# A change to a kernel

A Trainium2 kernel in Tile. Each change is traced through the code before it is run; then its result is given, and at the end why.

## The inputs

The reference program's inputs, by name, type and shape:

~~~text
x: float32 [384, 1024]
src: int32 [12672]
dst: int32 [12672]
edge_type_5: int32 [12672]
edge_type_6: int32 [12672]
L0_gnn_edge_type_weights: float32 [4]
L0_gnn_wq: float32 [1024, 1024]
L0_gnn_bq: float32 [1024]
L0_gnn_wk: float32 [1024, 1024]
L0_gnn_bk: float32 [1024]
L0_gnn_wv: float32 [1024, 1024]
L0_gnn_bv: float32 [1024]
L0_gnn_wiq: float32 [1024, 1024]
L0_gnn_biq: float32 [1024]
L0_gnn_wik: float32 [1024, 1024]
L0_gnn_bik: float32 [1024]
L0_gnn_wiv: float32 [1024, 1024]
L0_gnn_biv: float32 [1024]
L0_gnn_wo: float32 [1024, 1024]
L0_gnn_bo: float32 [1024]
L1_gnn_w_in: float32 [1024, 768]
L1_gnn_b_in: float32 [768]
L1_gnn_basis: float32 [2, 4, 768, 768]
L1_gnn_comp: float32 [2, 6, 4]
L1_gnn_root: float32 [2, 768, 768]
L1_gnn_conv_bias: float32 [2, 768]
L1_gnn_bn_gamma: float32 [2, 768]
L1_gnn_bn_beta: float32 [2, 768]
L1_gnn_w_out: float32 [768, 1024]
L1_gnn_b_out: float32 [1024]
L1_gnn_ln_gamma: float32 [1024]
L1_gnn_ln_beta: float32 [1024]
~~~

## The kernel

This version passes the check below. Parts that the changes do not touch are left out, as marked.

~~~python
import math
from contextlib import ExitStack
import numpy as np
import concourse.bass as bass
import concourse.tile as tile
from concourse import mybir
from concourse._compat import with_exitstack
F32 = mybir.dt.float32
F16 = mybir.dt.float16
BF16 = mybir.dt.bfloat16
I32 = mybir.dt.int32
AF = mybir.ActivationFunctionType
ALU = mybir.AluOpType
P = 128
N = 384
NT = N // P
E = 12672
EC = E // P
D = 1024
KD = D // P
H = 16
HD = D // H
DC = 768
KC = DC // P
HC = DC // 2
HN = N // 2
R = 6
B = 4
L = 2
LN_EPS = 1e-5
BN_EPS = 1e-5
NEG = -1e30
MT = 4
PER = 27
PAD = MT * PER
DEALT = 7
PIECES = (0, 1, 3, 6, 9, 12, 15, 18, 21, 24, PER)
MCELLS, ACELLS = N * N, N * R * N
BQ, BK, BV, BIQ, BIK, BIV, B_IN, CB, GAM, BET, NCOL = 0, 8, 16, 24, 32, 40, 48, 54, 66, 78, 90
R_BO, R_BOUT, R_LNG, R_LNB = range(4)
@with_exitstack
def gnn_kernel(ctx: ExitStack, tc: tile.TileContext, out, x, edges, chunks, cols, rows, small,
               wq, wk, wv, wiq, wik, wiv, wo, w_in, basis, root, w_out):
    nc = tc.nc
    PSUM = bass.MemoryType.PSUM
    ctx.enter_context(tc.manual_schedule(engines={mybir.EngineType.PE, mybir.EngineType.Pool, mybir.EngineType.SP,
                                                  mybir.EngineType.DVE}))
    const = ctx.enter_context(tc.tile_pool(name="const", bufs=1))
    wpool = ctx.enter_context(tc.tile_pool(name="wpool", bufs=5))
    keep = ctx.enter_context(tc.tile_pool(name="keep", bufs=1))
    tiny = ctx.enter_context(tc.tile_pool(name="tiny", bufs=4))
    tables = ctx.enter_context(tc.tile_pool(name="tables", bufs=1, space=bass.MemoryType.DRAM))
    psum = ctx.enter_context(tc.tile_pool(name="psum", bufs=1, space=PSUM))
    ring = list(range(8))
    def bank(i, name):
        return psum.tile([P, 512], F32, tag=f"bank{i}", name=name)
    def next_bank(name, among=range(8)):
        i = next(i for i in ring if i in among)
        ring.remove(i)
        ring.append(i)
        return bank(i, name)
    def wload(src, name):
        w = wpool.tile([P, *src.shape[1:]], F32, tag="w", name=name)
        nc.sync.dma_start(w, src)
        return w
    turn = [0]
    def evacuate(dst, src, bias=None, relu=False):
        turn[0] ^= 1
        if turn[0]:
            if relu:
                nc.scalar.activation(dst, src, AF.Relu, bias=0.0 if bias is None else bias)
            elif bias is not None:
                nc.scalar.activation(dst, src, AF.Identity, bias=bias)
            else:
                nc.scalar.copy(dst, src)
        elif relu:
            if bias is None:
                nc.vector.tensor_scalar(dst, src, 0.0, None, ALU.max)
            else:
                nc.vector.tensor_scalar(dst, src, bias, 0.0, ALU.add, ALU.max)
        elif bias is not None:
            nc.vector.tensor_scalar(dst, src, bias, None, ALU.add)
        else:
            nc.vector.tensor_copy(dst, src)
    x_sb = keep.tile([P, NT, D], F32, name="x_sb")
    for t in range(NT):
        nc.sync.dma_start(x_sb[:, t, :], x[t * P:(t + 1) * P, :])
    nat = const.tile([EC, 3, P], I32, name="nat")
    nc.sync.dma_start(nat, chunks)
    cell_n = const.tile([EC, P], F32, name="cell_n")
    keys_n = const.tile([EC, P], I32, name="keys_n")
    cols_sb = const.tile([P, NCOL], F32, name="cols_sb")
    nc.scalar.dma_start(cols_sb, cols)
    small_sb = const.tile([P, 52], F32, name="small_sb")
    jp = const.tile([P, P], I32, name="jp")
    nc.gpsimd.iota(jp, pattern=[[1, P]], base=0, channel_multiplier=-1)
    ident = const.tile([P, P], F32, name="ident")
    nc.vector.tensor_scalar(ident, jp, 0.0, None, ALU.is_equal)
    ones = const.tile([P, P], F32, name="ones")
    nc.gpsimd.memset(ones, 1.0)
    hT = keep.tile([P, KD, N], F32, tag="hT", name="hT")
    ps = next_bank("ps_warm")
    for _ in range(22):
        nc.tensor.matmul(ps[:, :P], ones, ones, start=True, stop=True)
    mask8 = keep.tile([P, NT, N], F32, tag="mask8", name="mask8")
    def row_sums(src, n=2):
        st = tiny.tile([P, 4, 6], F32, tag="st", name="st")[:, :n, :]
        for j in range(n):
            nc.vector.bn_stats(st[:, j, :], src(j))
        return st
    def row_spread(st):
        mv = tiny.tile([P, 2], F32, tag="mv", name="mv")
        nc.vector.bn_aggr(mv, st.rearrange("p a b -> p (a b)"))
        sd = tiny.tile([P, 1], F32, tag="sd", name="sd")
        nc.vector.tensor_scalar(sd, mv[:, 1:2], LN_EPS, None, ALU.add)
        nc.scalar.activation(sd, sd, AF.Sqrt)
        return mv, sd
    def spread_of_x(t):
        return row_spread(row_sums(lambda j: x_sb[:, t, j * 512:(j + 1) * 512]))
    def norm(t, h, mv, sd, parts=1):
        nc.vector.reciprocal(sd, sd)
        for cs in np.split(np.arange(D), parts):
            cs = slice(cs[0], cs[-1] + 1)
            nc.vector.tensor_scalar(h[:, cs], x_sb[:, t, cs], mv[:, 0:1], sd, ALU.subtract, ALU.mult)
    def relu_T(dst, t, h, turns=(None, None)):
        for k in range(0, KD, 4):
            ps = next_bank("ps_h")
            for j in range(4):
                nc.tensor.transpose(ps[:, j * P:(j + 1) * P], h[:, (k + j) * P:(k + j + 1) * P], ident)
            if turns[k // 4] is not None:
                turn[0] = turns[k // 4]
            evacuate(dst[:, k:k + 4, t * P:(t + 1) * P], ps.rearrange("p (k n) -> p k n", k=4), relu=True)
    mtab = [tables.tile([MCELLS + P, 1], F32, name=f"mtab{i}") for i in range(MT)]
    atab = [tables.tile([ACELLS + P, 1], F32, name=f"atab{i}") for i in range(2)]
    keys_d = tables.tile([PAD, P], I32, name="keys_d")
    def edge_steps(ep, none, zero):
        edges_i = ep.tile([P, 4, EC], I32, name="edges_i")
        nc.sync.dma_start(edges_i, edges)
        nc.sync.dma_start(small_sb, small.to_broadcast([P, 52]))
        def clear_mask(i):
            nc.sync.dma_start(mtab[i][:MCELLS, :].rearrange("(p f) o -> p (f o)", p=P), none)
        clear_mask(0)
        clear_mask(1)
        yield
        own = ep.tile([P, 2, PAD], F32, name="own")
        sr = ep.tile([P, EC], F32, name="sr")
        key = ep.tile([P, EC], F32, name="key")
# ... lines 148 to 151 left out
        part = ep.tile([P, 1], F32, name="part")
        nc.vector.tensor_scalar(part, jp[:, 0:1], -1.0, None, ALU.mult)
        away = ep.tile([P, 2, PAD], F32, name="away")
# ... lines 155 to 157 left out
        later = ep.tile([P, P], F32, name="later")
        nc.vector.tensor_scalar(later, jp, 0.0, None, ALU.is_gt)
        weigh = ep.tile([P, P], F32, name="weigh")
        nc.vector.tensor_scalar(weigh, later, 1023.0, 1.0, ALU.mult, ALU.add)
        sp = ep.tile([P, 3, 4], F32, name="sp")
# ... lines 163 to 165 left out
        nc.scalar.activation(sp[:, 0, :], sp[:, 0, :], AF.Ln)
        nc.vector.scalar_tensor_tensor(sp[:, 1, :], small_sb[:, 0:4], 0.0, sp[:, 0, :], ALU.max, ALU.add)
        nc.vector.tensor_scalar(sp[:, 2, :], sp[:, 1, :], 8.0, None, ALU.mult)
        code = ep.tile([P, EC], I32, name="code")
        nc.vector.tensor_scalar(code, edges_i[:, 2, :], 3.0, None, ALU.add)
        nc.vector.tensor_scalar(code, code, 3, None, ALU.bitwise_and)
        pick = ep.tile([P, EC], F32, name="pick")
        m_val = const.tile([P, EC], F32, name="m_val")
# ... lines 174 to 177 left out
        count = const.tile([P, 2, PAD], F32, name="count")
        at = const.tile([P, 2, PAD], I32, name="at")
        def tables_in(r):
            return MT if r < EC - (MT - 1) * PER else MT - 1
        def find_cells(p):
            r0, r1 = PIECES[p:p + 2]
            nt = tables_in(r0)
            keys, cells = [ep.tile([P, MT * 3, P], I32, tag=tag, name=tag, bufs=bufs)[:, :nt * (r1 - r0)]
# ... lines 186 to 190 left out
            def rounds(v):
                return v.rearrange("p (j c) -> p j c", j=MT)[:, :nt, r0:r1]
            def find(i, row, mine, times, least):
                for n in range(nt * (r1 - r0)):
                    c = n // (r1 - r0) * PER + r0 + n % (r1 - r0)
                    same = ep.tile([P, P], F32, tag="same", name="same", bufs=2)
                    nc.vector.scalar_tensor_tensor(same, row[:, n, :], mine[:, c:c + 1], times,
                                                   ALU.is_equal, ALU.mult, accum_out=count[:, i, c:c + 1])
                off = ep.tile([P, MT, 3], F32, tag="off", name="off", bufs=2)[:, :nt, :r1 - r0]
                nc.vector.scalar_tensor_tensor(off, rounds(count[:, i, :]), least, rounds(away[:, i, :]),
                                               ALU.is_ge, ALU.mult)
                nc.vector.tensor_tensor(rounds(at[:, i, :]), off, rounds(own[:, i, :]), ALU.add)
            find(0, cells, own[:, 0, :], later, 1.0)
            return lambda: find(1, keys, key, weigh, 1024.0)
        def put_mask(c):
            nc.gpsimd.indirect_dma_start(mtab[c // PER][:, :], bass.IndirectOffsetOnAxis(at[:, 0, c:c + 1], 0),
                                         m_val[:, c:c + 1], None)
        def put_count():
            i, c = next(counts)
            nc.gpsimd.indirect_dma_start(atab[0 if i < 18 - DEALT else i % 2][:, :],
                                         bass.IndirectOffsetOnAxis(at[:, 1, c:c + 1], 0),
                                         count[:, 1, c:c + 1], None, compute_op=ALU.add)
        def clear(i, r):
            nc.sync.dma_start(atab[i][:ACELLS, :].rearrange("(r p f) o -> r p (f o)", p=P, r=R)[r], zero)
        counts = enumerate(j * PER + r for r in range(PER) for j in range(tables_in(r)))
        def put_rounds(p):
            for r in range(*PIECES[p:p + 2]):
                for j in range(tables_in(r)):
                    put_mask(j * PER + r)
                if r >= DEALT:
                    put_count()
# ... lines 222 to 230 left out
        for step in range(2, 21):
            yield
            if step in (5, 9, 13, 16, 18, 19, 20):
                rest.pop(0)()
            for i in {5: (0,), 6: (1,), 7: (2, 3), 8: (4, 5)}.get(step, (step - 4,) if 10 <= step < 16 else ()):
                clear(i // R, i % R)
            if step in (3, 6, 8, 10, 12, 14, 17):
                rest.append(find_cells(max(3, step // 2 + 1)))
            for p in {8: (3,), 9: (4,), 10: (5,), 11: (6,), 16: (7, 8), 17: (9,)}.get(step, ()):
                put_rounds(p)
        yield
        for i in range(EC - PER + DEALT):
            put_count()
            if i == 1:
                V = [mask8] + [ep.tile([P, NT, N], F32, tag=f"V{j}", name=f"V{j}") for j in range(1, MT)]
                for v, tab in zip(V, mtab):
                    nc.gpsimd.dma_start(v, tab[:MCELLS, :].rearrange("(t p d) o -> p t (d o)", p=P, t=NT))
                for j, v in enumerate(V[1:]):
                    if j == 1:
                        yield
                    given = ep.tile([P, NT, N], F32, tag="given", name="given")
                    nc.vector.tensor_scalar(given, v, 4.0 * NEG, None, ALU.is_gt)
                    nc.vector.copy_predicated(mask8, given.bitcast(I32), v)
                for n in range(NT):
                    blk = mask8[:, n, n * P:(n + 1) * P]
                    bare = ep.tile([P, P], F32, tag="bare", name="bare", bufs=2)
                    nc.vector.scalar_tensor_tensor(bare, blk, 4.0 * NEG, ident, ALU.is_lt, ALU.mult)
                    nc.vector.copy_predicated(blk, bare.bitcast(I32), sp[:, 2, 3:4].to_broadcast([P, P]))
    A = None
    def mix(l, r, At, bs=range(B)):
        for b in bs:
            w = small_sb[:, 4 + (l * R + r) * B + b:][:, :1]
            if r == 0:
                nc.scalar.activation(At[:, b], A[:, r], AF.Identity, scale=w)
            else:
                nc.vector.scalar_tensor_tensor(At[:, b], A[:, r], w, At[:, b], ALU.mult, ALU.add)
    sums = {}
    def add_up(r):
        sums[r] = late.tile([P, N], F32, tag="sum", name="sum", bufs=4)
        nc.gpsimd.tensor_tensor(sums[r], A[:, r, 0, :], A[:, r, 1, :], ALU.add)
        nc.gpsimd.tensor_tensor(sums[r], sums[r], A[:, r, 2, :], ALU.add)
    def share(r):
        ps = next_bank("ps_cnt", ring[1:])
        nc.tensor.matmul(ps[:, :N], ones, sums[r], start=True, stop=True)
        rn = late.tile([P, N], F32, tag="rn", name="rn", bufs=2)
        nc.vector.tensor_scalar(rn, ps[:, :N], 1.0, None, ALU.max)
        nc.vector.reciprocal(rn, rn)
        nc.vector.tensor_tensor(A[:, r], A[:, r], rn[:, None, :].to_broadcast([P, NT, N]), ALU.mult)
        if r + 4 < R:
            add_up(r + 4)
    with ExitStack() as inner:
        ap = inner.enter_context(tc.tile_pool(name="attn", bufs=2))
        def act_tile(name):
            return ap.tile([P, KD, N], F32, tag="T", name=name, bufs=4)
        def quarter(X, i, j):
            return X[:, i * 4:i * 4 + 4, j * HN:(j + 1) * HN]
        def node_sum(T, i, X, dst):
            a, b = {1: (quarter(X, 0, 1), quarter(X, 0, 0)), 2: (quarter(X, 1, 1), T.get(1)),
                    3: (quarter(X, 1, 1), quarter(X, 0, 1)), 4: (quarter(X, 1, 0), T.get(2))}[i]
            nc.vector.tensor_tensor(dst, a, b, ALU.subtract)
            T[i] = dst
        def output_sums(a, S):
            for i, x, y, op in ((0, a[1][0], a[1][1], ALU.add), (1, S[:, 0], a[0][0], ALU.subtract),
                                (2, a[0][0], a[1][0], ALU.subtract), (3, a[0][1], S[:, 1], ALU.subtract)):
                nc.vector.tensor_tensor(S[:, i], x, y, op)
            return S
        def multiply(ps, a, b, start=False):
            for k in range(4):
                nc.tensor.matmul(ps, a[:, k, :], b[:, k, :], start=start and k == 0, stop=(k == 3),
                                 skip_group_check=not start)
        def open_banks(name):
            pb, pc, pa = [next_bank(name)[:, :HN] for _ in range(3)]
            return pa, pb, pc
        def project(w, src, bias, name, on_part=None, on_start=None):
            dst = act_tile(name)
            for part in range(4):
                wt_ = wload(w[part], f"w_{name}")
                ps = [next_bank(f"ps_{name}") for _ in range(2)]
                cuts = (slice(0, HN), slice(HN, N)) if src is hT and part == 0 else (slice(0, N),)
                for c in cuts:
                    for o in range(2):
# ... lines 312 to 317 left out
                for o in range(2):
                    oc = part * 2 + o
                    nc.scalar.activation(dst[:, oc, :], ps[o][:, :N], AF.Identity,
                                         bias=cols_sb[:, bias + oc:bias + oc + 1])
                fill(1)
                if on_part:
                    on_part(part, dst)
            return dst
        def fill(n):
            for _ in range(n):
                if next(steps, "end") == "end":
                    break
        boB = ap.tile([P, D], F32, name="boB", bufs=1)
        with tc.tile_pool(name="edge", bufs=1, side="right") as ep:
            none = ep.tile([P, NT * N], F32, tag="V1", name="none")
            nc.gpsimd.memset(none, 8.0 * NEG)
            zero = ep.tile([P, NT * N], F32, tag="V2", name="zero")
            nc.gpsimd.memset(zero, 0.0)
            xn = ap.tile([P, NT, D], F32, tag="T", name="xn", bufs=4)
            with tc.manual_schedule(engines={mybir.EngineType.Activation}):
                def norm_on_act(t, mv, sd):
                    nc.vector.reciprocal(sd, sd)
                    off = tiny.tile([P, 1], F32, tag="off1", name="off1")
                    nc.vector.scalar_tensor_tensor(off, mv[:, 0:1], -1.0, sd, ALU.mult, ALU.mult)
                    nc.scalar.activation(xn[:, t, :], x_sb[:, t, :], AF.Identity, bias=off, scale=sd)
                half = lambda t: lambda j: x_sb[:, t, j * 512:(j + 1) * 512]
                norm_on_act(0, *row_spread(row_sums(half(0))))
                ms1 = row_spread(row_sums(half(1)))
# ... lines 346 to 348 left out
                nc.vector.scalar_tensor_tensor(keys_n, cell_n, 8.0, nat[:, 2, :], ALU.mult, ALU.add)
                nc.gpsimd.dma_start(keys_d[:EC], keys_n)
                ms2 = row_spread(st2)
                relu_T(hT, 0, xn[:, 0, :], (0, 0))
# ... lines 353 to 355 left out
            def last_chunk():
                with tc.manual_schedule(engines={mybir.EngineType.Activation}):
                    relu_T(hT, 2, xn[:, 2, :], (1, 0))
            T = {}
            def sum_tile(i):
                return ep.tile([P, 4, HN], F32, tag=f"T{i}", name="T")
            plan = [(*i, part) for i in (("q2", wiq, BIQ), ("k", wk, BK), ("k2", wik, BIK), ("v", wv, BV)) for part in range(4)]
            loaded, S = [], []
            def prepare():
                name, w, _, part = plan[len(loaded)]
                wt_ = wload(w[part], f"w_{name}")
                loaded.append([[wt_[:, i * 4:i * 4 + 4, o * P:(o + 1) * P] for i in range(2)] for o in range(2)])
                S.append(output_sums(loaded[-1], ep.tile([P, 4, 4, P], F32, tag="S", name="S", bufs=2)))
            def sums_of_q(part, q):
                if part == 3:
                    prepare()
                for i in {2: (1,), 3: (2, 3, 4)}.get(part, ()):
                    node_sum(T, i, q, sum_tile(i))
            q = project(wq, hT, BQ, "q", sums_of_q, on_start=last_chunk)
            ctx.enter_context(tc.manual_schedule(engines={mybir.EngineType.Activation}))
            made = {}
            rest = lambda: None
            for n, (name, w, bias, part) in enumerate(plan):
                src = {"q2": q, "k2": made.get("k")}.get(name, hT)
                if part == 0:
# ... lines 381 to 383 left out
                if n == 6:
                    nc.sync.dma_start(boB, rows[R_BO:R_BO + 1, :].to_broadcast([P, D]))
                fill(1 + (n == 15))
                a, s = loaded[n], S[n]
                pa, pb, pc = open_banks(f"ps_{name}")
                quads = [[dst[:, 2 * part + o, j * HN:(j + 1) * HN] for j in range(2)] for o in range(2)]
                bs = [cols_sb[:, bias + 2 * part + o:][:, :1] for o in range(2)]
                multiply(pa, a[0][0], quarter(src, 0, 0), True)
                multiply(pc, s[:, 0], T[1], True)
                nc.scalar.activation(quads[0][0], pa, AF.Identity, bias=bs[0])
                nc.scalar.activation(quads[1][1], pc, AF.Identity, bias=bs[1])
                rest()
                multiply(pa, s[:, 1], T[2])
                nc.scalar.activation(quads[0][1], pa, AF.Identity, bias=bs[0])
                multiply(pb, a[0][1], quarter(src, 1, 0), True)
                nc.vector.tensor_tensor(quads[0][0], quads[0][0], pb, ALU.add)
                ends = part == 3 and name != "v"
                follow = dst if name == "k" else hT
                if ends:
                    node_sum(T, 1, follow, sum_tile(1))
# ... lines 404 to 407 left out
                if ends:
                    node_sum(T, 2, follow, sum_tile(2))
                    node_sum(T, 3, follow, sum_tile(3))
                def rest(pa=pa, a=a, t=T[4], out=quads[1][0], b=bs[1], follow=follow if ends else None):
                    multiply(pa, a[1][1], t)
                    nc.scalar.activation(out, pa, AF.Identity, bias=b)
                    if follow is not None:
                        node_sum(T, 4, follow, sum_tile(4))
                if name == "v" and part < NT:
# ... lines 417 to 420 left out
            def va(i, j):
                return v[:, j * 4:j * 4 + 4, i * P:(i + 1) * P]
            def vb(half, i, j):
                return wv2[half][i][:, :, j * 256:(j + 1) * 256]
            VS = [sum_tile(i).rearrange("p k n -> p (k n)")[:, :512].rearrange("p (k n) -> p k n", k=4)
# ... lines 426 to 429 left out
            def output_weights(half):
                if half:
                    T1, T2, T3, T4 = [t[:, i] for t in [ep.tile([P, 2, 4, 256], F32, tag="S", name="T", bufs=2)
                                                        for _ in range(2)] for i in range(2)]
                else:
                    T1, T2, T3, T4 = [ep.tile([P, 4, 256], F32, tag=tag, name="T", bufs=bufs)
                                      for tag, bufs in (("keys", 3),) * 3 + (("cells", 1),)]
                for dst, a, b in ((T1, vb(half, 0, 1), vb(half, 0, 0)), (T2, vb(half, 1, 1), T1),
                                  (T3, vb(half, 1, 1), vb(half, 0, 1)), (T4, vb(half, 1, 0), T2)):
                    nc.vector.tensor_tensor(dst, a, b, ALU.subtract)
                return T1, T2, T3, T4
            v2 = ap.tile([P, NT, D], F32, tag="T", name="v2", bufs=4)
            VT = [output_weights(half) for half in range(2)]
            vbanks = [[bank(i, "ps_v2") for i in range(3)], [next_bank("ps_v2", (4, 5, 6, 7)) for _ in range(3)]]
            def v_out(half, i, j):
                c = half * 512 + j * 256
                return v2[:, i, c:c + 256]
            def second_v(half):
                ps = next_bank("ps_v2", (4, 5, 6, 7))
                for k in range(KD):
                    nc.tensor.matmul(ps, v[:, k, 2 * P:], wv2[half][k // 4][:, k % 4, :],
                                     start=(k == 0), stop=(k == KD - 1))
                return lambda: nc.scalar.copy(v2[:, 2, half * 512:(half + 1) * 512], ps)
            def add_out(half, i, j, ps):
                nc.vector.tensor_tensor(v_out(half, i, j), v_out(half, i, j), ps, ALU.add)
            def v_products(half):
                pa, pb, pc = [ps[:, :256] for ps in vbanks[half]]
                T1, T2, T3, T4 = VT[half]
                multiply(pa, va(0, 0), vb(half, 0, 0), True)
                nc.scalar.copy(v_out(half, 0, 0), pa)
                yield
                multiply(pb, va(0, 1), vb(half, 1, 0), True)
                add_out(half, 0, 0, pb)
                yield
                multiply(pc, VS[0], T1, True)
                nc.scalar.copy(v_out(half, 1, 1), pc)
                yield
                multiply(pa, VS[1], T2)
                nc.scalar.copy(v_out(half, 0, 1), pa)
                yield
                multiply(pc, VS[3], vb(half, 1, 1))
                add_out(half, 0, 1, pc)
                yield
                pd = bank(3, "ps_v2")[:, :256] if half == 0 else next_bank("ps_v2", (4, 5, 6, 7))[:, :256]
                multiply(pd, va(1, 1), T4, True)
                multiply(pa, VS[2], T3)
                def last():
                    nc.scalar.copy(v_out(half, 1, 0), pa)
                    add_out(half, 1, 1, pa)
                    add_out(half, 1, 0, pd)
                yield last
            first, second = v_products(0), v_products(1)
            for products, n in ((first, 2), (second, 2), (first, 3)):
                for _ in range(n):
                    next(products)
            next(first)()
            for _ in range(3):
                next(second)
            fill(1)
            next(second)()
            fill(1000)
        late = ctx.enter_context(tc.tile_pool(name="late", bufs=1, side="right"))
        soft_stack = ExitStack()
        soft = soft_stack.enter_context(tc.tile_pool(name="soft", bufs=1, side="right"))
        At = late.tile([P, B, NT, N], F32, name="At")
        A = late.tile([P, R, NT, N], F32, tag="A", name="A")
        prA = keep.tile([P, KD, N], F32, tag="hT", name="prA")
        prB = soft.tile([P, KD, N], F32, name="prB")
        w_o = [[wload(wo[half, j], "w_o") for j in range(2)] for half in range(2)]
        attT = act_tile("attT")
        scale = 1.0 / math.sqrt(HD)
        STEPS = (H // 2) * NT
        def pair(g):
            return g // NT, g % NT
        def probs(g):
            i = g % 8
            return (prA if i < 4 else prB)[:, 2 * (i % 4):2 * (i % 4) + 2, :]
        score = {}
        def scores(g):
            hc, t = pair(g)
            score[g] = [bank(g % 2 * 2 + j, "ps_s") for j in range(2)]
            for j in range(2):
                ho = slice(j * HD, (j + 1) * HD)
                nc.tensor.matmul(score[g][j][:, :N], q2[ho, hc, t * P:(t + 1) * P], k2[ho, hc, :],
                                 start=True, stop=True)
        total = {}
        def exponents(g):
            t = g % NT
            total[g] = tiny.tile([P, 2], F32, tag="total", name="total")
            tops = tiny.tile([P, 2], F32, tag="top", name="top")
            s = []
            for j, ps in enumerate(score.pop(g)):
                s.append(soft.tile([P, N], F32, tag="s", name="s", bufs=4))
                nc.vector.tensor_tensor_reduce(s[j], ps[:, :N], mask8[:, t, :], -scale, 3.0e38,
                                               ALU.add, ALU.min, tops[:, j:j + 1])
            for j in range(2):
                nc.scalar.activation(probs(g)[:, j, :], s[j], AF.Exp, bias=tops[:, j:j + 1], scale=-1.0,
                                     accum_out=total[g][:, j:j + 1])
        def normalise(g):
            inv = tiny.tile([P, 2], F32, tag="inv", name="inv")
            nc.vector.reciprocal(inv, total.pop(g))
            for j in range(2):
                nc.vector.tensor_scalar(probs(g)[:, j, :], probs(g)[:, j, :], inv[:, j:j + 1], None, ALU.mult)
        def turned(g):
            return At[:, g % 4, 0:2, :]
        def turn_probs(g):
            p, m = pair(g)
            for j in range(2):
                ps = next_bank("ps_pT", (4, 5, 6))
                for t in range(NT):
                    nc.tensor.transpose(ps[:, t * P:(t + 1) * P], probs(NT * p + t)[:, j, m * P:(m + 1) * P], ident)
                (nc.scalar.copy if j else nc.vector.tensor_copy)(turned(g)[:, j, :], ps[:, :N])
        pso = {}
        def gather(g):
            p, m = pair(g)
            if m == 0:
                pso[p] = bank(7, "ps_o")
            for j in range(2):
                h = 2 * p + j
                nc.tensor.matmul(pso[p][j * HD:(j + 1) * HD, :N], v2[:, m, h * HD:(h + 1) * HD], turned(g)[:, j, :],
                                 start=(m == 0), stop=(m == NT - 1))
            if m == NT - 1:
                nc.scalar.activation(attT[:, p, :], pso.pop(p)[:, :N], AF.Identity, bias=cols_sb[:, BIV + p:BIV + p + 1])
        def multiply_o(ps, t, half, ks):
            for k in ks:
                nc.tensor.matmul(ps, attT[:, k, t * P:(t + 1) * P], w_o[half][k // 4][:, k % 4, :],
                                 start=(k == 0), stop=(k == KD - 1))
        LEAD = 5
# ... lines 558 to 570 left out
        for g in range(STEPS + 1):
# ... lines 572 to 580 left out
            if g == STEPS:
                ps_y = next_bank("ps_y", (0,))
                multiply_o(ps_y, 2, 0, range(KD - 1))
            if g > 0:
                gather(g - 1)
# ... lines 586 to 592 left out
        xtp = ctx.enter_context(tc.tile_pool(name="xtp", bufs=2, side="right"))
        spare = xtp.tile([P, 3, 4, HN], F32, tag="XT", name="spare")
        XT = xtp.tile([P, KC, N], F32, tag="XT", name="XT")
        T = {}
        S = At.rearrange("p b t n -> p (b t n)")
        S = [S[:, i * 2048:(i + 1) * 2048].rearrange("p (i k o) -> p i k o", i=4, k=4) for i in range(2)]
        a = [[[w_x[oc // 3][:, i * 4:i * 4 + 4, oc % 3 * P:(oc % 3 + 1) * P] for i in range(2)]
              for oc in (2 * p, 2 * p + 1)] for p in range(3)]
        xn = ap.tile([P, NT, D], F32, tag="T", name="xn", bufs=4)
        def oa(i, j):
            return attT[:, j * 4:j * 4 + 4, i * P:(i + 1) * P]
        def ob(half, i, j):
            return w_o[half][i][:, :, j * 256:(j + 1) * 256]
        space = A.rearrange("p r t n -> p (r t n)")
        OS = [space[:, i * 512:(i + 1) * 512].rearrange("p (k n) -> p k n", k=4) for i in range(4)]
        hspace = keep.tile([P, 3, 4, 256], F32, tag="hT", name="hspace")
        OT = [[space[:, 2304 + i * 1024:2304 + (i + 1) * 1024].rearrange("p (k n) -> p k n", k=4) for i in range(4)],
              [hspace[:, i] for i in range(3)] + [keep.tile([P, 4, 256], F32, tag="mask8", name="mspace")]]
        def output_weights(half):
            T1, T2, T3, T4 = OT[half]
            for dst, x, y in ((T1, ob(half, 0, 1), ob(half, 0, 0)), (T2, ob(half, 1, 1), T1),
                              (T3, ob(half, 1, 1), ob(half, 0, 1)), (T4, ob(half, 1, 0), T2)):
                nc.vector.tensor_tensor(dst, x, y, ALU.subtract)
                yield
        for _ in output_weights(0):
            pass
# ... lines 619 to 624 left out
        st = [tiny.tile([P, 4, 6], F32, tag="st", name="st") for _ in range(NT)]
        def add_y(t, c0, ps, done=True):
            cs = slice(c0, c0 + ps.shape[1])
            nc.vector.tensor_tensor(x_sb[:, t, cs], ps, x_sb[:, t, cs], ALU.add)
            for c in range(c0, cs.stop, 256) if done else ():
                nc.vector.bn_stats(st[t][:, c // 256, :], x_sb[:, t, c:c + 256])
        for half in range(2):
            T1, T2, T3, T4 = OT[half]
            pa, pb, pc, pd = [next_bank("ps_y", range(1, 8) if half else range(1, 7))[:, :256] for _ in range(4)]
            c0, c1 = half * 512, half * 512 + 256
            multiply(pa, oa(0, 0), ob(half, 0, 0), True)
            add_y(0, c0, pa, False)
            for _ in others:
                pass
            multiply(pb, oa(0, 1), ob(half, 1, 0), True)
            add_y(0, c0, pb)
            multiply(pc, OS[0], T1, True)
            add_y(1, c1, pc, False)
# ... lines 643 to 646 left out
            add_y(0, c1, pc)
            multiply(pd, oa(1, 1), T4, True)
            if half:
                norm(0, xn[:, 0, :], *row_spread(st[0]))
            add_y(1, c0, pd, False)
            multiply(pa, OS[2], T3)
            add_y(1, c0, pa)
            add_y(1, c1, pa)
        norm(1, xn[:, 1, :], *row_spread(st[1]))
        multiply_o(ps_y, 2, 0, [KD - 1])
        add_y(2, 0, ps_y)
        h2T = keep.tile([P, KD, N], F32, tag="hT", name="h2T")
        T4 = keep.tile([P, 4, HN], F32, tag="mask8", name="T4")
        for j in range(2):
            ps = next_bank("ps_y")[:, :256]
            for k in range(KD):
                nc.tensor.matmul(ps, attT[:, k, 2 * P:], w_o[1][k // 4][:, k % 4, j * 256:(j + 1) * 256],
                                 start=(k == 0), stop=(k == KD - 1))
            add_y(2, 512 + j * 256, ps)
            if j == 0:
                for t in range(2):
                    relu_T(h2T, t, xn[:, t, :], (0, 1))
        norm(2, xn[:, 2, :], *row_spread(st[2]), parts=2)
        tabs = [tab[:ACELLS, :].rearrange("(t p r d) o -> r p t (d o)", p=P, r=R, t=NT) for tab in atab]
        for r in range(2):
            nc.sync.dma_start(A[:, r], tabs[1][r])
        for r in range(R):
            nc.gpsimd.dma_start(A[:, r], tabs[0][r], accum_op=ALU.add)
            for n in {1: (2, 3), 2: (4,), 3: (5,)}.get(r, ()):
                nc.gpsimd.dma_start(A[:, n], tabs[1][n])
            if 0 < r < 5:
                add_up(r - 1)
        banks = [open_banks("ps_x") for _ in range(2)]
        def first_products(p):
            pa, pb, _ = banks[p]
            multiply(pa, a[p][0][0], quarter(h2T, 0, 0), True)
            multiply(pb, a[p][0][1], quarter(h2T, 1, 0), True)
        first_products(0)
        relu_T(h2T, NT - 1, xn[:, NT - 1, :], (0, 1))
# ... lines 686 to 688 left out
        node_sum(T, 4, h2T, T4)
        rest = lambda: None
        for p in range(3):
            s = S[p % 2]
            if p == 2:
                banks.append(open_banks("ps_x"))
                first_products(2)
            pa, pb, pc = banks[p]
            quads = [[XT[:, 2 * p + o, j * HN:(j + 1) * HN] for j in range(2)] for o in range(2)]
            bs = [cols_sb[:, B_IN + 2 * p + o:][:, :1] for o in range(2)]
            def add_up_quad(quad, ps):
                nc.vector.tensor_tensor(quad, quad, ps, ALU.add)
                nc.scalar.activation(quad, quad, AF.Relu)
            nc.scalar.activation(quads[0][0], pa, AF.Identity, bias=bs[0])
            add_up_quad(quads[0][0], pb)
            multiply(pc, s[:, 0], T[1], True)
            nc.scalar.activation(quads[1][1], pc, AF.Identity, bias=bs[1])
            rest()
            multiply(pa, s[:, 1], T[2])
            nc.scalar.activation(quads[0][1], pa, AF.Identity, bias=bs[0])
            multiply(pc, s[:, 3], quarter(h2T, 1, 1))
            add_up_quad(quads[0][1], pc)
# ... lines 711 to 714 left out
            def rest(pa=pa, x=a[p][1][1], quad=quads[1][0], b=bs[1]):
                multiply(pa, x, T[4])
                nc.scalar.activation(quad, pa, AF.Relu, bias=b)
        rest()
    with tc.tile_pool(name="conv", bufs=1) as cp:
        def block(X, n, i):
            return X.rearrange("p (c i) n -> p i c n", i=2)[:, i, :, n * P:(n + 1) * P]
        def node_sums(X):
            S = cp.tile([P, 4, 3, P], F32, tag="S", name="S")
            for i, a, b, op in ((0, block(X, 1, 0), block(X, 1, 1), ALU.add), (1, S[:, 0], block(X, 0, 0), ALU.subtract),
                                (2, block(X, 0, 0), block(X, 1, 0), ALU.subtract),
                                (3, block(X, 0, 1), S[:, 1], ALU.subtract)):
                nc.vector.tensor_tensor(S[:, i], a, b, op)
            return S
        def weight_sums(w):
            T13 = keep.tile([P, 3, 2, HC], F32, tag="hT", name="T13")
            T2 = keep.tile([P, 3, HC], F32, tag="mask8", name="T2")
            for c in range(3):
                nc.vector.tensor_tensor(T13[:, c], w[c][:, :, HC:], w[c][:, 0, :].rearrange("p (o d) -> p o d", o=2),
                                        ALU.subtract)
                nc.vector.tensor_tensor(T2[:, c], w[c][:, 1, HC:], T13[:, c, 0], ALU.subtract)
            return T13[:, :, 0], T2, T13[:, :, 1]
        def last_sums(w, T2):
            T4 = cp.tile([P, 3, HC], F32, tag="T4", name="T4")
            for c in range(3):
                nc.vector.tensor_tensor(T4[:, c], w[c][:, 1, :HC], T2[:, c], ALU.subtract)
            return T4
        w_first = [w_first[:3], w_first[3:]]
        def load_basis(l, b):
            w = w_first.pop(0) if w_first else []
            return w + [wload(basis[l, b, part], "w_c") for part in range(len(w), 3)]
        def shares(*rs):
            return lambda: [share(r) for r in rs]
        def mixes(l, r, *bs):
            return lambda: mix(l, r, At, bs)
        between = {(0, 1, 0): shares(0), (0, 1, 1): shares(1), (0, 1, 2): lambda: mix(0, 0, At),
                   (0, 1, 4): mixes(0, 1, 0, 1), (0, 2, 0): shares(2), (0, 2, 2): shares(3),
                   (0, 2, 4): mixes(0, 2, 0, 1), (0, 3, 0): shares(4), (0, 3, 1): shares(5),
                   (0, 3, 4): lambda: [mix(0, r, At, (0, 1)) for r in (3, 4, 5)],
                   **{(0, 4, r): mixes(0, r, 2, 3) for r in range(1, R)},
                   (1, 0, 0): mixes(1, 0, 0, 1, 2, 3)}
        for i in range(10):
            between[1, (i + 1) // 3, (i + 1) % 3] = mixes(1, 1 + i // 2, *((0, 1), (2, 3))[i % 2])
        def go_between(*site):
            between.pop(site, lambda: None)()
        S = node_sums(XT)
        w = load_basis(0, 0)
        T = weight_sums(w)
        for l in range(L):
            H_ = cp.tile([P, B, NT, DC], F32, tag="H", name="H")
            rest = lambda: None
            for b in range(B):
                hs = [[H_[:, b, n, i * HC:(i + 1) * HC] for i in range(2)] for n in range(NT)]
                pe, pf, pb, pc, pa = [next_bank("ps_g")[:, :N] for _ in range(5)]
                kept = ring[-2:]
                def times(ps, x, y, start=False):
                    for c in range(3):
                        nc.tensor.matmul(ps, x[:, c], y(c), start=start and c == 0, stop=(c == 2),
                                         skip_group_check=not start)
                for c in range(3):
                    for ps, n, i, o, first in ((pa, 0, 0, 0, True), (pe, 2, 0, 0, True), (pf, 2, 0, 1, True),
                                               (pb, 0, 1, 0, True), (pe, 2, 1, 0, False), (pf, 2, 1, 1, False)):
                        nc.tensor.matmul(ps, block(XT, n, i)[:, c], w[c][:, i, o * HC:(o + 1) * HC],
                                         start=(first and c == 0), stop=(c == 2 and (i == 1 or ps is pa)))
                    if c == 0:
                        rest()
                        T4 = last_sums(w, T[1])
                    go_between(l, b, c)
                nc.scalar.copy(hs[0][0], pa)
                nc.vector.tensor_tensor(hs[0][0], hs[0][0], pb, ALU.add)
                times(pc, S[:, 0], lambda c: T[0][:, c], True)
                nc.scalar.copy(hs[2][0], pe)
                nc.scalar.copy(hs[2][1], pf)
                nc.scalar.copy(hs[1][1], pc)
                times(pa, S[:, 1], lambda c: T[1][:, c])
                nc.scalar.copy(hs[0][1], pa)
                times(pc, S[:, 3], lambda c: w[c][:, 1, HC:])
                nc.vector.tensor_tensor(hs[0][1], hs[0][1], pc, ALU.add)
                times(pa, S[:, 2], lambda c: T[2][:, c])
                nc.vector.tensor_tensor(hs[1][1], hs[1][1], pa, ALU.add)
                def rest(pa=pa, X=XT, T4=T4, dst=hs[1][0]):
                    times(pa, block(X, 1, 1), lambda c: T4[:, c])
                    nc.scalar.copy(dst, pa)
                if b + 1 < B:
                    w = load_basis(l, b + 1)
                    T = weight_sums(w)
                go_between(l, b, 4)
            w = [wload(root[l, part], "w_c") for part in range(3)]
            XN = xtp.tile([P, KC, N], F32, tag="XT", name="XN")
            pr = [next_bank("ps_c", [i for i in range(8) if i not in kept])[:, :N] for _ in range(KC)]
            for k in range(KC):
                for o in range(KC):
# ... lines 807 to 811 left out
            room2 = keep.tile([P, KD * N], F32, tag="hT", name="room2")
            spaces = [room2[:, 2304:]]
            if l + 1 < L:
                spaces += [v.rearrange("p i k o -> p (i k o)")[:, i * 768:(i + 1) * 768] for v, n in
                           ((cp.tile([P, 4, 3, P], F32, tag="S", name="sums"), 2),
                            (wpool.tile([P, 2, 6, P], F32, tag="w", name="sums"), 2)) for i in range(n)]
                spaces.append(cp.tile([P, 3, HC], F32, tag="T4", name="sums").rearrange("p c d -> p (c d)")[:, :768])
                w = load_basis(l + 1, 0)
            else:
                room = late.tile([P, R * NT * N], F32, tag="A", name="room")
                spaces += [room[:, 3 * D + i * 768:3 * D + (i + 1) * 768] for i in range(5)]
                rowsB = room[:, :3 * D].rearrange("p (j d) -> p j d", j=3)
                for j, r in enumerate((R_BOUT, R_LNG, R_LNB)):
                    nc.scalar.dma_start(rowsB[:, j, :], rows[r:r + 1, :].to_broadcast([P, D]))
            def measure(o):
                nc.vector.tensor_tensor(XN[:, o, :], XN[:, o, :], XT[:, o, :], ALU.add)
                st = tiny.tile([P, 6], F32, tag="stb", name="stb")
                nc.vector.bn_stats(st, XN[:, o, :])
                mv = tiny.tile([P, 2], F32, tag="mvb", name="mvb")
                nc.vector.bn_aggr(mv, st)
                sc = tiny.tile([P, 3], F32, tag="sc", name="sc")
                nc.vector.tensor_scalar(sc[:, 0:1], mv[:, 1:2], BN_EPS, None, ALU.add)
                nc.scalar.activation(sc[:, 0:1], sc[:, 0:1], AF.Sqrt)
                return o, mv, sc
            def normalise_layer(o, mv, sc):
                c = l * KC + o
                nc.vector.reciprocal(sc[:, 0:1], sc[:, 0:1])
                nc.vector.tensor_tensor(sc[:, 1:2], sc[:, 0:1], cols_sb[:, GAM + c:GAM + c + 1], ALU.mult)
                nc.vector.tensor_tensor(sc[:, 2:3], mv[:, 0:1], sc[:, 1:2], ALU.mult)
                nc.vector.tensor_tensor(sc[:, 2:3], cols_sb[:, BET + c:BET + c + 1], sc[:, 2:3], ALU.subtract)
                nc.vector.tensor_scalar(XN[:, o, :], XN[:, o, :], sc[:, 1:2], sc[:, 2:3], ALU.mult, ALU.add)
            def begin(o):
                c = l * KC + o
                nc.scalar.activation(XN[:, o, :], pr[o], AF.Identity, bias=cols_sb[:, CB + c:CB + c + 1])
            def h(o, i):
                return H_.rearrange("p b n d -> p (b n) d")[:, i * 6:i * 6 + 6, o * P:(o + 1) * P]
            def q(i, j):
                return At.rearrange("p b n d -> p (b n) d")[:, i * 6:i * 6 + 6, j * HN:(j + 1) * HN]
            def times(ps, x, y, start=False, stop=True):
                for c in range(6):
                    nc.tensor.matmul(ps, x[:, c], y[:, c], start=start and c == 0, stop=stop and c == 5,
                                     skip_group_check=True)
            T1, T2 = [room2[:, i * 1152:(i + 1) * 1152].rearrange("p (c d) -> p c d", c=6) for i in range(2)]
            T4 = keep.tile([P, 6, HN], F32, tag="mask8", name="T4")
# ... lines 856 to 861 left out
            def feature_sums(p):
                s0, s1, s3 = spaces[p % 2 * 3:][:3]
                o0, o1 = 2 * p, 2 * p + 1
                S.append((s0, s1, h(o1, 0), s3))
                for dst, x, y, op in ((s0, h(o1, 0), h(o1, 1), ALU.add), (s1, s0, h(o0, 0), ALU.subtract),
                                      (h(o1, 0), h(o0, 0), h(o1, 0), ALU.subtract),
                                      (s3, h(o0, 1), s1, ALU.subtract)):
                    nc.vector.tensor_tensor(dst, x, y, op)
                    yield
            S = []
            for _ in feature_sums(0):
                pass
            pairs = KC // 2
            def take(o, j, ps):
                dst = XN[:, o, j * HN:(j + 1) * HN]
                nc.vector.tensor_tensor(dst, dst, ps, ALU.add)
            def rectify(o):
                nc.scalar.activation(XN[:, o, :], XN[:, o, :], AF.Relu)
                return o
            def first_of(p):
                pa = next_bank("ps_c", range(8))[:, :HN]
                times(pa, h(2 * p, 0), q(0, 0), True)
                return pa
# ... lines 885 to 891 left out
            for p in range(pairs):
                last = p == pairs - 1
                sums = iter(()) if last else feature_sums(p + 1)
                o0, o1 = 2 * p, 2 * p + 1
                pc = next_bank("ps_c")[:, :HN]
                times(pc, S[p][0], T1, True)
                take(o1, 1, pc)
# ... lines 899 to 907 left out
                if last:
                    pd = next_bank("ps_c")[:, :HN]
                    times(pd, h(o1, 1), T4, True)
                    normalise_layer(*ready)
# ... lines 912 to 928 left out
            XT = XN
            if l + 1 < L:
                S = node_sums(XT)
                T = weight_sums(w)
# ... lines 933 to 935 left out
        hf_ = cp.tile([P, NT, D], F32, tag="H", name="hf")
        for t in range(NT):
# ... lines 938 to 947 left out
            st = tiny.tile([P, 4, 6], F32, tag="st", name="st")
# ... lines 949 to 960 left out
def _by_outputs(w, n):
    *lead, i, o = w.shape
    w = w.reshape(*lead, i // P, P, n, o // n)
    m = len(lead)
    return w.transpose(*range(m), m + 2, m + 1, m, m + 3)
def _by_rows(w, n):
    *lead, i, o = w.shape
    w = w.reshape(*lead, n, i // P // n, P, o)
    m = len(lead)
    return w.transpose(*range(m), m, m + 2, m + 1, m + 3)
def _by_inputs(w):
    i, o = w.shape
    return w.reshape(2, i // P // 2, P, 2, o // 2).transpose(3, 0, 2, 1, 4)
def _column(v):
    return v.reshape(-1, P).T
def kernel(**inputs):
# ... lines 977 to 1000 left out
    args = [nc.dram_tensor(k, v.shape, mybir.dt.from_np(v.dtype), kind="ExternalInput").ap()
            for k, v in arrays.items()]
    out = nc.dram_tensor("out", (N, D), F32, kind="ExternalOutput").ap()
# ... lines 1004 to 1007 left out
~~~

## The check

Each version is built for the chip and then run in the instruction-level simulator with its race detector on. The run must end, and the outputs must be finite and agree with the reference within bounds. A version can fail by a data race, a semaphore race, a deadlock, NaN or inf, wrong values, a read of memory that it has not written, or a refusal by the build. The simulator fills memory that was never written with NaN and refuses most reads of bytes that still belong to an earlier tile. Tile gives a tile its slot at its first write; tiles of one tag take their slots in the order in which the code first writes them, while other ready work may be reordered; a deadlock over slots is found when the kernel is built.

## Change 1, to the kernel above

~~~diff
--- before.py
+++ after.py
@@ -98,6 +98,8 @@
     nc.vector.tensor_scalar(ident, jp, 0.0, None, ALU.is_equal)
     ones = const.tile([P, P], F32, name="ones")
     nc.gpsimd.memset(ones, 1.0)
+    minus = const.tile([P, 1], F32, name="minus")
+    nc.gpsimd.memset(minus, -1.0)
     hT = keep.tile([P, KD, N], F32, tag="hT", name="hT")
     ps = next_bank("ps_warm")
     for _ in range(22):
@@ -245,9 +247,7 @@
                 V = [mask8] + [ep.tile([P, NT, N], F32, tag=f"V{j}", name=f"V{j}") for j in range(1, MT)]
                 for v, tab in zip(V, mtab):
                     nc.gpsimd.dma_start(v, tab[:MCELLS, :].rearrange("(t p d) o -> p t (d o)", p=P, t=NT))
-                for j, v in enumerate(V[1:]):
-                    if j == 1:
-                        yield
+                for v in V[1:]:
                     given = ep.tile([P, NT, N], F32, tag="given", name="given")
                     nc.vector.tensor_scalar(given, v, 4.0 * NEG, None, ALU.is_gt)
                     nc.vector.copy_predicated(mask8, given.bitcast(I32), v)
@@ -265,15 +265,17 @@
             else:
                 nc.vector.scalar_tensor_tensor(At[:, b], A[:, r], w, At[:, b], ALU.mult, ALU.add)
     sums = {}
+    taken = []
     def add_up(r):
         sums[r] = late.tile([P, N], F32, tag="sum", name="sum", bufs=4)
         nc.gpsimd.tensor_tensor(sums[r], A[:, r, 0, :], A[:, r, 1, :], ALU.add)
         nc.gpsimd.tensor_tensor(sums[r], sums[r], A[:, r, 2, :], ALU.add)
     def share(r):
-        ps = next_bank("ps_cnt", ring[1:])
+        ps = next_bank("ps_cnt", [i for i in range(8) if i not in taken])
         nc.tensor.matmul(ps[:, :N], ones, sums[r], start=True, stop=True)
         rn = late.tile([P, N], F32, tag="rn", name="rn", bufs=2)
-        nc.vector.tensor_scalar(rn, ps[:, :N], 1.0, None, ALU.max)
+        nc.scalar.activation(rn, ps[:, :N], AF.Relu, bias=minus)
+        nc.scalar.activation(rn, rn, AF.Identity, bias=ones[:, 0:1])
         nc.vector.reciprocal(rn, rn)
         nc.vector.tensor_tensor(A[:, r], A[:, r], rn[:, None, :].to_broadcast([P, NT, N]), ALU.mult)
         if r + 4 < R:
@@ -440,12 +442,12 @@
                 return T1, T2, T3, T4
             v2 = ap.tile([P, NT, D], F32, tag="T", name="v2", bufs=4)
             VT = [output_weights(half) for half in range(2)]
-            vbanks = [[bank(i, "ps_v2") for i in range(3)], [next_bank("ps_v2", (4, 5, 6, 7)) for _ in range(3)]]
+            vbanks = [[bank(i, "ps_v2") for i in range(3)], [next_bank("ps_v2", (i,)) for i in (4, 5, 6)]]
             def v_out(half, i, j):
                 c = half * 512 + j * 256
                 return v2[:, i, c:c + 256]
             def second_v(half):
-                ps = next_bank("ps_v2", (4, 5, 6, 7))
+                ps = next_bank("ps_v2", (5 + half,))
                 for k in range(KD):
                     nc.tensor.matmul(ps, v[:, k, 2 * P:], wv2[half][k // 4][:, k % 4, :],
                                      start=(k == 0), stop=(k == KD - 1))
@@ -470,7 +472,7 @@
                 multiply(pc, VS[3], vb(half, 1, 1))
                 add_out(half, 0, 1, pc)
                 yield
-                pd = bank(3, "ps_v2")[:, :256] if half == 0 else next_bank("ps_v2", (4, 5, 6, 7))[:, :256]
+                pd = bank(3, "ps_v2")[:, :256] if half == 0 else next_bank("ps_v2", (7,))[:, :256]
                 multiply(pd, va(1, 1), T4, True)
                 multiply(pa, VS[2], T3)
                 def last():
@@ -485,9 +487,8 @@
             next(first)()
             for _ in range(3):
                 next(second)
-            fill(1)
+            fill(1000)
             next(second)()
-            fill(1000)
         late = ctx.enter_context(tc.tile_pool(name="late", bufs=1, side="right"))
         soft_stack = ExitStack()
         soft = soft_stack.enter_context(tc.tile_pool(name="soft", bufs=1, side="right"))
@@ -658,7 +659,7 @@
         h2T = keep.tile([P, KD, N], F32, tag="hT", name="h2T")
         T4 = keep.tile([P, 4, HN], F32, tag="mask8", name="T4")
         for j in range(2):
-            ps = next_bank("ps_y")[:, :256]
+            ps = next_bank("ps_y", range(1, 8))[:, :256]
             for k in range(KD):
                 nc.tensor.matmul(ps, attT[:, k, 2 * P:], w_o[1][k // 4][:, k % 4, j * 256:(j + 1) * 256],
                                  start=(k == 0), stop=(k == KD - 1))
@@ -747,11 +748,11 @@
             return lambda: [share(r) for r in rs]
         def mixes(l, r, *bs):
             return lambda: mix(l, r, At, bs)
-        between = {(0, 1, 0): shares(0), (0, 1, 1): shares(1), (0, 1, 2): lambda: mix(0, 0, At),
-                   (0, 1, 4): mixes(0, 1, 0, 1), (0, 2, 0): shares(2), (0, 2, 2): shares(3),
-                   (0, 2, 4): mixes(0, 2, 0, 1), (0, 3, 0): shares(4), (0, 3, 1): shares(5),
-                   (0, 3, 4): lambda: [mix(0, r, At, (0, 1)) for r in (3, 4, 5)],
-                   **{(0, 4, r): mixes(0, r, 2, 3) for r in range(1, R)},
+        between = {(0, 2, 0): shares(0), (0, 2, 1): shares(1),
+                   (0, 2, 2): lambda: [share(2), mix(0, 0, At, (0, 1))],
+                   (0, 2, 4): lambda: [share(3), mix(0, 0, At, (2, 3))],
+                   (0, 3, 0): shares(4), (0, 3, 1): shares(5),
+                   (0, 3, 4): lambda: [mix(0, r, At) for r in range(1, R)],
                    (1, 0, 0): mixes(1, 0, 0, 1, 2, 3)}
         for i in range(10):
             between[1, (i + 1) // 3, (i + 1) % 3] = mixes(1, 1 + i // 2, *((0, 1), (2, 3))[i % 2])
@@ -765,7 +766,9 @@
             rest = lambda: None
             for b in range(B):
                 hs = [[H_[:, b, n, i * HC:(i + 1) * HC] for i in range(2)] for n in range(NT)]
-                pe, pf, pb, pc, pa = [next_bank("ps_g")[:, :N] for _ in range(5)]
+                pe, pf, pb, pc, pa = [next_bank("ps_g", [i for i in range(8) if i not in taken[-1:]])[:, :N]
+                                      for _ in range(5)]
+                taken[:] = ring[-5:]
                 kept = ring[-2:]
                 def times(ps, x, y, start=False):
                     for c in range(3):
~~~

### Trace

**Step 1, inventory by hunk.**
- `minus`: new const tile [P,1] F32, set by a Pool memset to -1.0.
- `edge_steps`: the `yield` at `j == 1` of the mask merge is removed.
- `share`: the bank choice excludes `taken`; the DVE max becomes two ACT instructions into `rn`.
- `vbanks`, `second_v`, second `pd`: banks pinned to 4, 5, 6; 5 and 6; 7.
- End of the V phase: `fill(1000)` moves ahead of the last `next(second)()`, replacing `fill(1)`.
- Residual loop `ps_y`: bank 0 excluded.
- `between`: shares and mixes for layer 0 move to b = 2 and 3.
- Conv: the five banks exclude `taken[-1:]`; `taken[:] = ring[-5:]`.

**Step 2, `minus` and the new clamp.** Does someone write each bias before it is read? `nc.gpsimd.memset(minus, -1.0)` writes all 128 partitions near the start, and `ones[:, 0:1]` is filled by `nc.gpsimd.memset(ones, 1.0)`. Both are const tiles with one writer, so Tile orders the ACT reads after them. `rn` = Relu(x - 1), then + 1. For count 0: Relu(-1) = 0, then 1. For count 5: 4, then 5. This equals max(x, 1), exactly for small integer counts. The Trainium skill's ScalarE page gives `func(scale * in + bias)` with a [128,1] pointer bias, and ScalarE may read PSUM. The second activation is in place with equal shapes. Space grows by one tiny slot. Legal and equal.

**Step 3, the removed yield.** Does a merge now read a V tile that is not loaded? The DMAs `nc.gpsimd.dma_start(v, tab...)` for all four tables are issued before the loop, and each `given` reads its `v`, a tracked dependency. `given` has one slot; each use ends at `copy_predicated` before the next allocation. The generator only has one section fewer, and `fill` stops at "end". The loop makes 99 - 27 + 7 = 79 `put_count` calls; rounds 7 to 26 made 20; 99 in all, as `counts` holds. Unchanged.

**Step 4, `fill(1000)` moved.** Before, part of the tail stood ahead of `next(second)()`; now all of it does. The second generator has given 2 + 3 = 5 yields, so `next(second)` issues the pd and pa products and returns `last`. The tail uses Pool DMAs and DVE mask work, no PE. DVE's `add_out` for the second half then follows the merges. The merges depend on the mask tables, whose scatters and finds are earlier in the program; none depends on `v2` or on banks 4 to 7. No backward edge, only delay. The work still ends inside the `ep` pool, before `late` opens.

**Step 5, pinned V banks.** First half: banks 0, 1, 2, with pd = 3. Second: pa = 4, pb = 5, pc = 6, pd = 7. Could any of 4 to 7 hold a tile whose reader is issued later? The one deferred use in the v projection is `rest` with `pa`. Its final call lies in unprinted lines. `v_products(0)` and the VS sums need complete `v`, so the old code too needed that before reusing banks. All accesses of second's pa, pb, pc are in program order, and pd goes to 7, distinct from them.
`second_v(half)` uses bank 5, then 6. Its calls are not printed. No printed line calls it before the last `next(second)()`, after which 5 and 6 have been read by `add_out` and `v_out` copies. `turn_probs` rotates over 4, 5, 6, and evacuates each before returning, so a later `second_v` finds finished tiles. With second_v at 5 and 6 the ring among these three begins at 4, as good a start as the old rotation offered. How long the returned copy is deferred is not visible.

**Step 6, residual `ps_y`.** Bank 0 held `ps_y` until `add_y(2, 0, ps_y)`, issued just before. For j = 0 one bank of 1 to 7 is taken and read by `add_y`; `relu_T` then takes four others, possibly bank 0, whose read is already issued. For j = 1 another of 1 to 7. Each is evacuated at once. Then two `open_banks` take six banks, and `relu_T(h2T, 2)` takes the two left, provided the unprinted lines add none, as before. At p = 2, the oldest three are those of `banks[0]`, whose deferred `pa` was used by `rest()` in p = 1.

**Step 7, conv banks by hand.** Call the ring a to h at b = 0. `taken` is empty: a, b, c, d, e; pa = e. At b = 1 the ring is f, g, h, a, b, c, d, e; picks f, g, h, a, b; pa = b; e is excluded and `rest` writes it at c = 0. At b = 2 the ring is c, d, e, f, g, h, a, b; picks c, d, e, f, g; pa = g. Bank e is free, as its `rest` ran in b = 1.
Shares in b = 2 may use h, a, b. share(0) at c = 0 comes after `rest()` of bank b: takes h. share(1): a. share(2): b. share(3) at site 4: h again, read by ACT already. None is in `taken`, so the pending pa = g is safe.

**Step 8, b = 3 and beyond.** Ring: c, d, e, f, g, a, b, h. Without g: c, d, e, f, a; pc = f, pa = a. `kept = ring[-2:]` is f, a, copied before any share. share(4) takes g after `rest()` finished g at c = 0; share(5) takes b. `pr` needs six banks outside f and a: exactly six. The pending pa in a stays untouched. Layer 1, b = 0 excludes bank a as well, leaving seven for five. `taken` is a list changed in place, so `share` sees it. No bank cycle.

**Step 9, data of the shares and mixes.** share(0) needs `sums[0]`; `add_up(0..3)` were issued at r = 1..4 of the A loads. share(0) calls `add_up(4)`, share(1) `add_up(5)`; four `sum` slots, and each share's matmul precedes reuse. `rn` has two slots, read in order by DVE. mix(0,0) for b 0, 1 at (0,2,2), for 2, 3 at (0,2,4), both after share(0). Then mix(0, r) for r = 1..5 at (0,3,4), after share(5) at (0,3,1). Is a mix lost with the `(0, 4, r)` sites? All four b are covered by the default `bs=range(B)`. Each `At[:, b]` gets r = 0 first, then 1 to 5, and is whole before `q(...)` reads it after the b loop. Missing sites fall to `between.pop(site, lambda: None)`. Layer 1 sites are unchanged.

**Step 10, ACT and DVE order.** ACT is manual here: share's two activations wait on a PE matmul issued earlier; DVE's reciprocal waits on them; ACT's later mix waits on DVE. All edges run forward in program order.

**Step 11, weighing.** No printed line yields a fault. The riskiest new access is the share matmul amid a deferred `pa`; `[i for i in range(8) if i not in taken]` closes it. What remains open is the unprinted use of `second_v`. The forecast is that the version passes.

Verdict before the run: it passes the check (chance of passing: 86 in 100).

### Result

The version passed the check. It also gave the right result on a Trainium2 chip.

## Why change 1 passed

A near version deadlocked:

~~~text
DeadlockException: Deadlock detected!
Tile w_c_3703 (needed by I-3704, InstDMACopy from kernel.py::64) is waiting for a slot of tag 'w' of pool 'wpool' (bufs=5); all of that tag's slots are held by w_c_3605, w_c_3607, w_c_3609, w_c_3699, w_c_3701.
Tile ps_cnt_3670 (needed by I-3671, InstMatmult from kernel.py::274) is waiting for a slot of tag 'bank4' of pool 'psum' (bufs=1); all of that tag's slots are held by ps_g_3619.
If the tiles on a line above must be live at the same time, raise bufs= for their tag or give some of them another tag.
  line 1004, in kernel: with tile.TileContext(nc) as tc:
~~~

From that version to this one:

~~~diff
--- before.py
+++ after.py
@@ -266,4 +266,5 @@
                 nc.vector.scalar_tensor_tensor(At[:, b], A[:, r], w, At[:, b], ALU.mult, ALU.add)
     sums = {}
+    taken = []
     def add_up(r):
         sums[r] = late.tile([P, N], F32, tag="sum", name="sum", bufs=4)
@@ -271,5 +272,5 @@
         nc.gpsimd.tensor_tensor(sums[r], sums[r], A[:, r, 2, :], ALU.add)
     def share(r):
-        ps = next_bank("ps_cnt", ring[1:])
+        ps = next_bank("ps_cnt", [i for i in range(8) if i not in taken])
         nc.tensor.matmul(ps[:, :N], ones, sums[r], start=True, stop=True)
         rn = late.tile([P, N], F32, tag="rn", name="rn", bufs=2)
@@ -766,5 +767,7 @@
             for b in range(B):
                 hs = [[H_[:, b, n, i * HC:(i + 1) * HC] for i in range(2)] for n in range(NT)]
-                pe, pf, pb, pc, pa = [next_bank("ps_g")[:, :N] for _ in range(5)]
+                pe, pf, pb, pc, pa = [next_bank("ps_g", [i for i in range(8) if i not in taken[-1:]])[:, :N]
+                                      for _ in range(5)]
+                taken[:] = ring[-5:]
                 kept = ring[-2:]
                 def times(ps, x, y, start=False):
~~~

The weakest place is `share(2)` at site `(0, 2, 2)`. It runs after the last accumulating matmuls into `pe`, but before `nc.scalar.copy(hs[2][0], pe)`. With a to h as the ring at b = 0, b = 2 holds c to g. `[i for i in range(8) if i not in taken]`, with `taken[:] = ring[-5:]`, leaves h, a and b for shares 0, 1 and 2.

The near version's `ring[1:]` protects only the oldest bank. Shares 0 and 1 take a and b; share 2 then takes c, which is `pe`. Counting ids agrees: `ps_g_3619` is the first of the five tiles and `ps_cnt_3670` is this share. Its matmul waits for that bank; ACT's two clamp activations wait for the matmul; the copy that would free `pe` stands behind them on ACT. The matmuls that free `w_c_3605`, `w_c_3607` and `w_c_3609` stand behind the share on PE, so `w_c_3703` waits too.

The rule comes from the code and the message: a bank with `bufs=1` cannot be retaken ahead of its last reader if, on an in-order engine, that reader is queued behind instructions that wait for the new tile in the bank. The passing kernel kept `ring[1:]` safely because each b held only two shares, which fell on idle banks.

The trace in hindsight. Step 7 decided it: its bank lists recount correctly, h, a, b for shares 0 to 2 and h again for share 3, none among c to g. Step 11 names only the deferred `pa`; the near run shows the uncopied `pe` to be another bank that the same list guards. Step 10's forward ACT and DVE edges hold because step 7 keeps the bank free. The counts in steps 3 and 4 also recount: 79 + 20 = 99, and five yields before `last`. Steps 5 and 6 partly rested on left-out lines (`second_v` calls, the residual middle). The pass settles those doubts for the build and this run.

To carry over. When a bank-taking helper is moved between the matmuls and evacuations of a loop that holds several single-buffer PSUM banks, list the held banks at each call site. Check that none chosen still awaits a copy queued behind the helper's own instructions.
